# A change to a kernel

A Trainium2 kernel in raw Bass. Each change is traced through the code before it is run; then its result is given, and at the end why.

## The inputs

From the reference program:

~~~python
kernel_name = 'mk_macaron_d2_jaxref_r8_79d56a'
~~~

The reference program's inputs, by name, type and shape:

~~~text
L0_attn_x: float32 [16, 256, 128]
L0_attn_Wqkv: float32 [128, 3072]
L0_attn_Wout: float32 [1024, 128]
L0_ffn_router_w: float32 [8, 128]
L0_ffn_w_fc: float32 [8, 512, 128]
L0_ffn_w_proj: float32 [8, 128, 512]
L0_ffn_shared_fc: float32 [512, 128]
L0_ffn_shared_proj: float32 [128, 512]
L1_attn_Wq: float32 [128, 128]
L1_attn_bq: float32 [128]
L1_attn_Wk: float32 [128, 32]
L1_attn_bk: float32 [32]
L1_attn_Wv: float32 [128, 32]
L1_attn_bv: float32 [32]
L1_attn_Wo: float32 [128, 128]
L1_attn_bo: float32 [128]
L1_ffn_centroids: float32 [64, 128]
L1_ffn_expert_biases: float32 [64]
L1_ffn_Ws_up: float32 [128, 64]
L1_ffn_Ws_down: float32 [64, 128]
L1_ffn_W_up: float32 [64, 128, 64]
L1_ffn_W_down: float32 [64, 64, 128]
~~~

## The kernel

This version passes the check below. Parts that the changes do not touch are left out, as marked.

~~~python
from contextlib import ExitStack
import concourse.bass as bass
from concourse import mybir
ALU = mybir.AluOpType
ACT = mybir.ActivationFunctionType
F32 = mybir.dt.float32
F32R = mybir.dt.float32r
BF16 = mybir.dt.bfloat16
U32 = mybir.dt.uint32
AX_X = mybir.AxisListType.X
P = 128
D = 128
TILES = 32
GT = 4
GROUPS = TILES // GT
BT = 2
BATCHES = TILES // BT
N = GT * P
E0, FF0 = 8, 512
E1, FF1, TOPK1 = 64, 64, 8
NC0 = (E0 + 1) * FF0 // P
SH0 = FF0 // P
# ... lines 23 to 25 left out
WINDOW = 64
UPB = 3
LAG = 5
RING = 6
HR = 6
RR = 3
EPS = 1e-5
MASKED = -1e30
PIECE = 768
PHASES = ("F0", "A0", "F0", "F1", "A1", "F1")
ITEMS = {"F0": GROUPS, "F1": GROUPS, "A0": BATCHES, "A1": BATCHES}
class Signal:
    def __init__(self, sem, **per):
        self.sem, self.per = sem, per
    def at(self, ph, it, k):
        base = sum(self.per.get(q, 0) * ITEMS[q] for q in PHASES[:ph])
        return it * self.per.get(PHASES[ph], 0) + (base + k)
    def past(self, ph, it, k):
        return not isinstance(it, int) or it * self.per[PHASES[ph]] + k > 0
POOL_LO = (5, 8, 11, 14, 16, 18, 20, 22, 24, 28)
class Attention:
    def __init__(self, kind, heads_a_chunk, dh, jobs):
        self.kind, self.heads_a_chunk, self.dh = kind, heads_a_chunk, dh
        self.rows = P // heads_a_chunk
        self.chunks = HEADS // heads_a_chunk
        self.group = 2 * heads_a_chunk
        self.scale = dh ** -0.5
        self.jobs = jobs
        assert len(jobs) % 2 == 0
    def before(self, item, index):
        back = 0
        while item >= -1:
            index -= 2
            if index < 0:
                index += len(self.jobs)
                back += 1
                item = {3: 2, 2: 1, 1: 1, 0: -1, -1: -2}[item]
                if item == -2:
                    return None
            _, name, number = self.jobs[index]
            if (item not in (-1, 0) or name in NEXT) and (item < 2 or name not in NEXT):
                return back, name, number
HEADS = 16
NEXT = ("XT", "QK", "V")
A0 = Attention("A0", 2, DH0, [
    (3, "XT", 0), (5, "QK", 0), (7, "Y", 0), (7, "QK", 1), (8, "QK", 2), (9, "QK", 3), (10, "V", 0),
    (11, "QK", 4), (11, "V", 1), (12, "QK", 5), (13, "QK", 6), (13, "V", 2), (14, "QK", 7), (15, "V", 3)])
A1 = Attention("A1", 4, DH1, [
    (3, "XT", 0), (5, "QK", 0), (7, "Y", 0), (8, "QK", 1), (10, "QK", 2), (11, "QK", 3), (13, "V", 0), (14, "V", 1)])
TURN_LAG = 4
PV_LAG = 5
O_LAG = 6
PR = 8
def late(u, lag, it, par, first):
    h = u - lag
    if 0 <= h < HEADS:
        return it, par, h
    if h < 0 and not first:
        return it - 1, 1 - par, h + HEADS
    return None
def steps(last):
    return range(HEADS + (O_LAG if last else 0))
def build(nc, x_in, w0_in, router_in, wqkv_in, wout_in, w1_in, cent_in, bias1_in, const_in, sel_in,
          wa1_in, bqk1_in, wo1_in, brow1_in, out):
    with ExitStack() as ctx:
        def sem(name):
            return ctx.enter_context(nc.semaphore(name))
        at = {"byte": 0}
        def place(name, shape, dt, region=None):
            size = 4 if dt in (F32, F32R, U32) else 2
            for n in shape[1:]:
                size *= n
            size = (size + 31) // 32 * 32
            where = region if region is not None else at
            t = nc.alloc_sbuf_tensor_at(name, shape, dt, offset=where["byte"])
            where["byte"] += size
            assert where["byte"] <= where.get("end", 224 * 1024), name
            return t
        A_START, A_SIZE = 1280, NC0 * 256 * 4 * 2
        B_START, B_SIZE = A_START + A_SIZE, NC1 * 256 * 4 * 2 + 4096
        at["byte"] = B_START + B_SIZE
        def region_a():
            return {"byte": A_START, "end": A_START + A_SIZE}
        def region_b():
            return {"byte": B_START, "end": B_START + B_SIZE}
# ... lines 111 to 134 left out
        def ffn_scratch(tag, r):
            return {
                "r": place("r" + tag, [P, RR, N], F32, r),
                "h": place("h" + tag, [P, HR, N], F32, r),
                "hhi": place("hhi" + tag, [P, RING, N], F32R, r),
                "hlo": place("hlo" + tag, [P, RING, N], F32R, r),
            }
# ... lines 142 to 157 left out
        ra = region_a()
# ... lines 159 to 169 left out
        e_w = place("e_w", [P, GT, E1], F32, ra)
        e_s = place("e_s", [P, 4, GT], F32, ra)
        e_cw = place("e_cw", [P, GT, E1], F32, ra)
        e_r1 = place("e_r1", [P, GT, E1], F32, ra)
        e_r2 = place("e_r2", [P, GT, E1], F32, ra)
        parts = place("parts", [P, GT, 2, 3, 32], BF16, ra)
        rb = region_b()
        wqkv_hi = place("wqkv_hi", [P, 3 * HEADS * DH0], F32R, rb)
        wqkv_lo = place("wqkv_lo", [P, 3 * HEADS * DH0], F32R, rb)
        wout = place("wout", [P, 8, D], F32, rb)
        ra = dict(after_consts)
        wa1_hi = place("wa1_hi", [P, 1024 + P], F32R, ra)
        wa1_lo = place("wa1_lo", [P, 1024 + P], F32R, ra)
        wo1 = place("wo1", [P, KV1, D], F32, ra)
        brow1 = place("brow1", [1, P + D + P], F32, ra)
        bqk1 = place("bqk1", [P, 16], F32, ra)
        lo_row = place("lo_row", [P, 4], F32, ra)
        qk_t = place("qk_t", [P, 2, 2, 256], F32, ra)
        qk_h = place("qk_h", [P, 2, 2, 256], F32R, ra)
        qk1 = place("qk1", [P, 2, 4, 2, 256], F32R, ra)
        v1 = place("v1", [P, 2, BT, P], F32, ra)
        ot1 = place("ot1", [P, 4, 256], F32, ra)
        MASKEDS = {"A0": place("masked0", [P, 2, 320], F32, rb), "A1": place("masked1", [P, 2, 320], F32, ra)}
        PTS = {"A0": place("pt0", [P, 4, 384], F32), "A1": place("pt1", [P, 4, 384], F32, ra)}
        PROBS = {"A0": place("probs0", [P, PR, 384], F32, rb), "A1": place("probs1", [P, PR, 384], F32, ra)}
        negmax = place("negmax", [P, PR, BT], F32)
        sums = place("sums", [P, PR, BT], F32)
        rsums = place("rsums", [P, PR, BT], F32)
        v0 = place("v0", [P, 2, BT, HEADS * DH0], F32, rb)
        ot0 = place("ot0", [P, 8, 256], F32, rb)
        qk0 = place("qk0", [P, 2, 8, 2, 256], F32)
        QK = {"A0": qk0, "A1": qk1}
        OT = {"A0": ot0, "A1": ot1}
        bank = [ctx.enter_context(nc.psum_tensor(f"bank{i}", [P, 512], F32)) for i in range(8)]
        MISC = 6
        def acc_bank(par):
            return bank[3 + 4 * par]
# ... lines 207 to 220 left out
        carried = sem("carried")
        def carry(eng):
            eng.sem_inc(carried, 1)
        var_ready = Signal(sem("var_ready"), F0=1, F1=1, A0=1, A1=1)
# ... lines 225 to 229 left out
        xt_lo = Signal(sem("xt_lo"), F0=1, F1=1, A0=1, A1=1)
# ... lines 231 to 244 left out
        def wait_lo(eng, ph, it, c):
            nch = NC0 if PHASES[ph] == "F0" else NC1
            if c < 0:
                it, c = it - 1, c + nch
            if isinstance(it, int) and it < 0:
                return
            if PHASES[ph] == "F1" and c in POOL_LO:
                eng.wait_ge(lo_pool.sem, lo_pool.at(ph, it, POOL_LO.index(c) + 1))
            else:
                others = sum(q < c for q in POOL_LO) if PHASES[ph] == "F1" else 0
                eng.wait_ge(lo_ready.sem, lo_ready.at(ph, it, c + 1 - others))
        down_done = Signal(sem("down_done"), F0=NC0, F1=NC1)
        xe_ready = Signal(sem("xe_ready"), F0=E0)
        xe_turned = Signal(sem("xe_turned"), F0=E0)
        xe_hi = Signal(sem("xe_hi"), F0=E0)
        xe_lo = Signal(sem("xe_lo"), F0=E0)
        cb_done = Signal(sem("cb_done"), F1=NC1 - 1)
        scores = Signal(sem("scores"), A0=HEADS, A1=HEADS)
        masked_ready = Signal(sem("masked_ready"), A0=HEADS, A1=HEADS)
        exp_done = Signal(sem("exp_done"), A0=HEADS, A1=HEADS)
        p_turned = Signal(sem("p_turned"), A0=HEADS, A1=HEADS)
        pt_ready = Signal(sem("pt_ready"), A0=HEADS, A1=HEADS)
        pv_done = Signal(sem("pv_done"), A0=HEADS, A1=HEADS)
        rsum_ready = Signal(sem("rsum_ready"), A0=HEADS, A1=HEADS)
        p_ready = Signal(sem("p_ready"), A0=HEADS, A1=HEADS)
        qk_done = Signal(sem("qk_done"), A0=8, A1=4)
        qk_ready = Signal(sem("qk_ready"), A0=8, A1=4)
        qk_parts = Signal(sem("qk_parts"), A1=4)
        v_done = Signal(sem("v_done"), A0=4, A1=2)
        v_ready = Signal(sem("v_ready"), A0=4, A1=2)
        ot_ready = Signal(sem("ot_ready"), A0=4, A1=2)
        def job_read(a, name):
            return {"XT": xt_lo, "QK": qk_ready if a is A0 else qk_parts, "V": v_ready, "Y": x_added}[name]
        acc_copied = Signal(sem("acc_copied"), F0=1, F1=1)
        y_turned = Signal(sem("y_turned"), F0=1, F1=1)
        y_done = Signal(sem("y_done"), A0=1, A1=1)
        x_added = Signal(sem("x_added"), F0=1, F1=1, A0=1, A1=1)
        pieces = []
        def add_pieces(dram, hi, lo, cols):
            first = len(pieces)
            for c in range(0, cols, PIECE):
                n = min(PIECE, cols - c)
                pieces.append((dram[:, c:c + n], hi[:, c:c + n], lo[:, c:c + n], n))
            return first, len(pieces)
        def flat(t):
            return t[:].rearrange("p c k -> p (c k)")
        P0 = add_pieces(w0_in, flat(w0hi), flat(w0lo), NC0 * 256)
        PA0 = add_pieces(wqkv_in, wqkv_hi[:], wqkv_lo[:], 3 * HEADS * DH0)
        P1 = add_pieces(w1_in, flat(w1hi), flat(w1lo), NC1 * 256)
        PA1 = add_pieces(wa1_in, wa1_hi[:], wa1_lo[:], 1024 + P)
        PIECES = {PHASES.index(kind): p for kind, p in (("F0", P0), ("A0", PA0), ("F1", P1), ("A1", PA1))
                  if kind in PHASES}
        CPP = PIECE // 256
        block = ctx.enter_context(nc.Block())
        def items(eng, ph, item):
            n = ITEMS[PHASES[ph]]
            item(0, 0, True, False)
            with eng.Fori(0, n // 2 - 1) as k:
                item(2 * k + 1, 1, False, False)
                item(2 * k + 2, 0, False, False)
            item(n - 1, 1, False, True)
        def enter(eng, ph):
            if ph:
                eng.wait_ge(phase_done, 4 * ph)
        def leave(eng):
            eng.drain().then_inc(phase_done, 1)
        @block.sync
        def _(sp):
            xv = x_in.rearrange("b (u p) d -> p (b u) d", p=P)
            ov = out.rearrange("b (u p) d -> p (b u) d", p=P)
            sp.dma_start(x[:, 0:GT, :], xv[:, 0:GT, :]).then_inc(dma_x0, 16)
            sp.dma_start(ident[:], const_in[:, 256:384]).then_inc(dma_const, 16)
            sp.dma_start(router[:, 0:8], router_in).then_inc(dma_const, 16)
            sp.dma_start(router[:, 8:72], cent_in).then_inc(dma_const, 16)
            sp.dma_start(mask[:], const_in[:, 384:704]).then_inc(dma_const, 16)
            sp.dma_start(iota8[:], const_in[:, 704:712]).then_inc(dma_const, 16)
            for i, (dram, _, _, n) in enumerate(pieces):
                if i == PA0[0]:
                    sp.wait_ge(phase_done, 4 * PHASES.index("A0"))
                    sp.dma_start(wout[:], wout_in.rearrange("(c p) d -> p c d", p=P)).then_inc(dma_wout, 16)
                if i == P1[0]:
                    sp.wait_ge(phase_done, 4 * PHASES.index("F1"))
                    sp.dma_start(sel[:], sel_in[0:96, 0:2048].rearrange("p (c k) -> p c k", c=16)).then_inc(dma_sel, 16)
                    sp.dma_start(ident_b[:], sel_in[:, 2048:2176]).then_inc(dma_sel, 16)
                    sp.dma_start(e_bias[:], bias1_in.rearrange("(a e) -> a e", a=1).broadcast_to([P, E1])).then_inc(dma_sel, 16)
                if i == PA1[0]:
                    sp.wait_ge(phase_done, 4 * PHASES.index("A1"))
                    sp.dma_start(wo1[:], wo1_in.rearrange("(c p) d -> p c d", p=P)).then_inc(dma_a1, 16)
                    sp.dma_start(bqk1[:], bqk1_in[:, 0:16]).then_inc(dma_a1, 16)
                    sp.dma_start(lo_row[:], bqk1_in[:, 16:20]).then_inc(dma_a1, 16)
                    sp.dma_start(brow1[:], brow1_in).then_inc(dma_a1, 16)
                if i >= 2:
                    sp.wait_ge(w_lo, i - 1)
                sp.dma_start(stage[:, i % 2, 0:n], dram).then_inc(dma_stage[i % 2], 16)
                if i == 1:
                    for g in range(1, GROUPS):
                        sp.dma_start(x[:, GT * g:GT * g + GT, :], xv[:, GT * g:GT * g + GT, :]).then_inc(dma_x, 16)
            for q in range(4):
                sp.wait_ge(x_added.sem, x_added.at(len(PHASES) - 1, 2 * q + 1, 1))
                sp.dma_start(ov[:, 8 * q:8 * q + 8, :], x[:, 8 * q:8 * q + 8, :]).then_inc(dma_out, 16)
            sp.wait_ge(dma_out, 64)
        @block.gpsimd
        def _(pool):
            nc.gpsimd.memset(phalf[:], 0.5).then_inc(consts_made, 1)
            nc.gpsimd.memset(nhalf[:], -0.5).then_inc(consts_made, 1)
            pool.wait_ge(consts_made, 2)
            def piece_hi(i):
                _, hi, _, n = pieces[i]
                pool.wait_ge(dma_stage[i % 2], 16 * (i // 2 + 1))
                nc.gpsimd.tensor_scalar(hi, stage[:, i % 2, 0:n], 1.0, 1.0, ALU.mult, ALU.mult).then_inc(w_hi, 1)
            def rstd_of(ph, it, tiles):
                pool.wait_ge(var_ready.sem, var_ready.at(ph, it, 1))
                nc.gpsimd.tensor_tensor(rstd[:, 0:tiles], var[:, 0:tiles], nhalf[:, 0:tiles],
                                        ALU.pow).then_inc(rstd_ready.sem, 1)
            def sqrt_of(ph, it):
                pool.wait_ge(gate_dve.sem, gate_dve.at(ph, it, 14))
                nc.gpsimd.tensor_tensor(g_sq[:].rearrange("p t k -> p (t k)"), g_w[:].rearrange("p t k -> p (t k)"),
                                        phalf[:, 0:8], ALU.pow).then_inc(gate_sqrt.sem, 1)
            def gated_x(ph, it, par, e):
                if e == 0:
                    pool.wait_ge(gate_dve.sem, gate_dve.at(ph, it, gate_dve.per["F0"]))
                if xe_turned.past(ph, it, e - 1):
                    pool.wait_ge(xe_turned.sem, xe_turned.at(ph, it, e - 1))
                carry(pool)
                for j in range(GT):
# ... lines 370 to 372 left out
            def f0_item(ph):
                def item(it, par, first, last):
                    for c in range(NC0):
# ... lines 376 to 387 left out
                        s = (par * NC0 + c)
                        pool.wait_ge(h_ready.sem, h_ready.at(ph, it, c + 1))
                        if down_done.past(ph, it, c + 1 - RING):
                            pool.wait_ge(down_done.sem, down_done.at(ph, it, c + 1 - RING))
                        carry(pool)
                        nc.gpsimd.tensor_scalar(f0["hhi"][:, s % RING, :], f0["h"][:, s % HR, :], 1.0, 1.0,
                                                ALU.mult, ALU.mult).then_inc(hi_ready.sem, 1)
                return item
            def f1_item(ph):
                def item(it, par, first, last):
                    if first and ph in PIECES:
                        for i in range(P1[0] + 2, P1[1]):
                            piece_hi(i)
                    for c in range(NC1):
                        if c == 7 and not last:
                            rstd_of(ph, it + 1, GT)
                        if c in POOL_LO:
                            lo_of_pool(ph, it, par, c)
                return item
            def lo_of_pool(ph, it, par, c):
                s = par * NC1 + c
                pool.wait_ge(hi_ready.sem, hi_ready.at(ph, it, c + 1))
                nc.gpsimd.tensor_tensor(f1["hlo"][:, s % RING, :], f1["h"][:, s % HR, :],
                                        f1["hhi"][:, s % RING, :].bitcast(F32), ALU.subtract).then_inc(lo_pool.sem, 1)
            def attention_item(ph):
                def item(it, par, first, last):
                    for u in range(HEADS):
                        if u == 0 and not last:
                            rstd_of(ph, it + 1, BT)
                        norm_of(ph, it, u)
                return item
            def norm_of(ph, it, u):
                pool.wait_ge(rsum_ready.sem, rsum_ready.at(ph, it, u + 1))
                carry(pool)
                for t, keys in enumerate((slice(0, 128), slice(192, 384))):
                    p = PROBS[PHASES[ph]][:, u % PR, keys]
                    ins = nc.gpsimd.tensor_scalar(p, p, rsums[:, u % PR, t:t + 1], 1.0, ALU.mult, ALU.mult)
                ins.then_inc(p_ready.sem, 1)
            for ph, kind in enumerate(PHASES):
                enter(pool, ph)
                if ph in PIECES:
                    piece_hi(PIECES[ph][0])
                    piece_hi(PIECES[ph][0] + 1)
                if kind in ("F0", "F1"):
                    rstd_of(ph, 0, GT)
                    if kind == "F0":
                        sqrt_of(ph, 0)
                    items(pool, ph, f0_item(ph) if kind == "F0" else f1_item(ph))
                else:
                    rstd_of(ph, 0, BT)
                    nc.gpsimd.memset(PROBS[kind][:, :, 128:192], 0.0).then_inc(probs_zeroed, 1)
                    for i in range(PIECES[ph][0] + 2, PIECES[ph][1]):
                        piece_hi(i)
                    items(pool, ph, attention_item(ph))
                leave(pool)
        @block.scalar
        def _(act):
            def xt_hi_of(ph, it, par, tiles):
                n = tiles * P
                act.wait_ge(xn_turned.sem, xn_turned.at(ph, it, 1))
                nc.scalar.activation(xthi[:, par, 0:n], bank[MISC][:, 0:n], ACT.Copy).then_inc(xt_hi.sem, 1)
            def acc_out(ph, it, par):
                act.wait_ge(down_done.sem, down_done.at(ph, it + 1, 0))
                if y_turned.past(ph, it, 0):
                    act.wait_ge(y_turned.sem, y_turned.at(ph, it, 0))
                nc.scalar.activation(acc_sb[:], acc_bank(par)[:], ACT.Copy).then_inc(acc_copied.sem, 1)
            def gate_exp_of(ph, it):
                act.wait_ge(gate_dve.sem, gate_dve.at(ph, it, 2))
                nc.scalar.activation(g_x[:], g_e[:], ACT.Exp).then_inc(gate_exp.sem, 1)
            def gate_sig_of(ph, it):
                act.wait_ge(logits_read.sem, logits_read.at(ph, it, 1))
                nc.scalar.activation(e_sig[:], bank[MISC][:, 0:GT * E1].rearrange("p (t e) -> p t e", t=GT),
                                     ACT.Sigmoid).then_inc(gate_sig.sem, 1)
            def cwt_of(ph, it, par):
                act.wait_ge(cw_turned.sem, cw_turned.at(ph, it, 1))
                nc.scalar.activation(cwt[:, par, :, :].rearrange("p h n -> p (h n)"),
                                     bank[MISC][0:96, :].bitcast(BF16), ACT.Copy).then_inc(cwt_ready.sem, 1)
            def xe_hi_of(ph, it, e):
                act.wait_ge(xe_turned.sem, xe_turned.at(ph, it, e + 1))
                used = SH0 + SH0 * (e - 1)
                if e >= 2:
                    act.wait_ge(up_done.sem, up_done.at(ph, it, used))
                elif up_done.past(ph, it, 0):
                    act.wait_ge(up_done.sem, up_done.at(ph, it, 0) - (1 - e) * SH0)
                nc.scalar.activation(xehi[:, e % 2, :], bank[4 + e % 2][:], ACT.Copy).then_inc(xe_hi.sem, 1)
            def act_of(ph, it, par, c, func, f, nch):
                s = par * nch + c
                act.wait_ge(up_done.sem, up_done.at(ph, it, c + 1))
                if h_ready.past(ph, it, c + 1 - RR):
                    act.wait_ge(h_ready.sem, h_ready.at(ph, it, c + 1 - RR))
                nc.scalar.activation(f["r"][:, s % RR, :], bank[s % UPB][:], func).then_inc(act_done.sem, 1)
            def square_of(ph, it, par, c):
                s = par * NC0 + c
                act.wait_ge(act_done.sem, act_done.at(ph, it, c + 1))
                wait_lo(act, ph, it, c - HR)
                nc.scalar.activation(f0["h"][:, s % HR, :], f0["r"][:, s % RR, :], ACT.Square).then_inc(h_ready.sem, 1)
# ... lines 484 to 503 left out
            def hi_of(ph, it, par, c):
                s = par * NC1 + c
                act.wait_ge(h_ready.sem, h_ready.at(ph, it, c + 1))
                if down_done.past(ph, it, c + 1 - RING):
                    act.wait_ge(down_done.sem, down_done.at(ph, it, c + 1 - RING))
                nc.scalar.activation(f1["hhi"][:, s % RING, :], f1["h"][:, s % HR, :], ACT.Copy).then_inc(hi_ready.sem, 1)
# ... lines 510 to 527 left out
            def exp_of(ph, it, par, u):
                act.wait_ge(masked_ready.sem, masked_ready.at(ph, it, u + 1))
                if p_turned.past(ph, it, u + 1 - PR):
                    act.wait_ge(p_turned.sem, p_turned.at(ph, it, u + 1 - PR))
                for t in range(BT):
                    masked = MASKEDS[PHASES[ph]]
                    src = masked[:, u % 2, 0:128] if t == 0 else masked[:, u % 2, 128:320]
                    dst = PROBS[PHASES[ph]][:, u % PR, slice(0, 128) if t == 0 else slice(192, 384)]
                    ins = nc.scalar.activation(dst, src, ACT.Exp, bias=negmax[:, u % PR, t:t + 1], scale=-1.0,
                                               accum_out=sums[:, u % PR, t:t + 1])
                ins.then_inc(exp_done.sem, 1)
            def job_act(ph, a, it, par, name, i):
                b = bank[6 + [j[1:] for j in a.jobs].index((name, i)) % 2]
                if name == "XT":
                    act.wait_ge(xn_turned.sem, xn_turned.at(ph, it, 1))
                    if v_done.past(ph, it - 1, 0):
                        act.wait_ge(v_done.sem, v_done.at(ph, it - 1, 0))
                        act.wait_ge(qk_done.sem, qk_done.at(ph, it - 1, 0))
                    nc.scalar.activation(xthi[:, par, 0:256], b[:, 0:256], ACT.Copy).then_inc(xt_hi.sem, 1)
                if name == "QK":
                    act.wait_ge(qk_done.sem, qk_done.at(ph, it, i + 1))
                    if a is A0 and scores.past(ph, it - 1, 0):
                        act.wait_ge(scores.sem, scores.at(ph, it - 1, 0))
                    if a is A0:
                        nc.scalar.activation(qk0[:, par, i, :, :].rearrange("p w n -> p (w n)"), b[:],
                                             ACT.Copy).then_inc(qk_ready.sem, 1)
                    else:
                        if qk_ready.past(ph, it, i - 1):
                            act.wait_ge(qk_ready.sem, qk_ready.at(ph, it, i - 1))
                        for w in range(2):
                            src, col = b[:, 256 * w:256 * w + 256], 2 * i + w
                            nc.scalar.activation(qk_h[:, i % 2, w, :], src, ACT.Identity, bias=bqk1[:, col:col + 1])
                            ins = nc.scalar.activation(qk_t[:, i % 2, w, :], src, ACT.Identity,
                                                       bias=bqk1[:, 8 + col:9 + col], scale=lo_row[:, w:w + 1])
                        ins.then_inc(qk_parts.sem, 1)
                if name == "V":
                    act.wait_ge(v_done.sem, v_done.at(ph, it, i + 1))
                    if pv_done.past(ph, it - 1, 0):
                        act.wait_ge(pv_done.sem, pv_done.at(ph, it - 1, 0))
                    if a is A0:
                        half, t = divmod(i, 2)
                        nc.scalar.activation(v0[:, par, t, 512 * half:512 * half + 512], b[:], ACT.Copy).then_inc(v_ready.sem, 1)
                    else:
                        nc.scalar.activation(v1[:, par, i, :], b[:, 0:P], ACT.Copy).then_inc(v_ready.sem, 1)
            def o_out(ph, a, it, k):
                act.wait_ge(pv_done.sem, pv_done.at(ph, it, a.group * (k + 1)))
                if k == 0 and y_done.past(ph, it, 0):
                    act.wait_ge(y_done.sem, y_done.at(ph, it, 0))
                nc.scalar.activation(OT[a.kind][:, 2 * k:2 * k + 2, :].rearrange("p c n -> p (c n)"),
                                     bank[4 + k % 2][:], ACT.Copy).then_inc(ot_ready.sem, 1)
            def attention_item(ph, a):
                def item(it, par, first, last):
                    for u in steps(last):
                        if u < HEADS:
                            exp_of(ph, it, par, u)
                        out_of = late(u, O_LAG, it, par, first)
                        if out_of and (out_of[2] + 1) % a.group == 0:
                            o_out(ph, a, out_of[0], out_of[2] // a.group)
                        for step, name, i in a.jobs:
                            if step == u and name in NEXT and not last:
                                job_act(ph, a, it + 1, 1 - par, name, i)
                return item
            for ph, kind in enumerate(PHASES):
                enter(act, ph)
                if kind in ("A0", "A1"):
                    a = A0 if kind == "A0" else A1
                    if a is A1:
                        act.wait_ge(dma_a1, 64)
                    for _, name, i in a.jobs:
# ... lines 597 to 609 left out
        def _(dve):
            def piece_lo(i):
                _, hi, lo, n = pieces[i]
                dve.wait_ge(w_hi, i + 1)
                nc.vector.tensor_tensor(lo, stage[:, i % 2, 0:n], hi.bitcast(F32), ALU.subtract).then_inc(w_lo, 1)
            def stats_of(ph, it, tiles, step):
                if step == 0:
                    for j in range(tiles):
# ... lines 618 to 628 left out
            def xn_of(ph, it, par, tiles):
                dve.wait_ge(rstd_ready.sem, rstd_ready.at(ph, it, 1))
                for j in range(tiles):
                    ins = nc.vector.tensor_scalar(xn[:, par, j, :], x[:, bass.ds(it * tiles + j, 1), :].rearrange("p a d -> p (a d)"),
                                                  mv[:, j, 0:1], rstd[:, j:j + 1], ALU.subtract, ALU.mult)
                ins.then_inc(xn_ready.sem, 1)
            def xt_lo_of(ph, it, par, tiles, b=None):
                n = tiles * P
                b = bank[MISC] if b is None else b
                dve.wait_ge(xt_hi.sem, xt_hi.at(ph, it, 1))
                nc.vector.tensor_tensor(xtlo[:, par, 0:n], b[:, 0:n], xthi[:, par, 0:n].bitcast(F32),
                                        ALU.subtract).then_inc(xt_lo.sem, 1)
            def x_add(ph, it):
                dve.wait_ge(y_turned.sem, y_turned.at(ph, it, 1))
                xs = x[:, bass.ds(it * GT, GT), :].rearrange("p t d -> p (t d)")
                nc.vector.scalar_tensor_tensor(out=xs, in0=bank[MISC][:], scalar=0.5, in1=xs,
                                               op0=ALU.mult, op1=ALU.add).then_inc(x_added.sem, 1)
            def bc(ap, n):
                return ap.unsqueeze(2).broadcast_to([P, GT, n])
            def gate0(ph, it, par, k):
# ... lines 649 to 655 left out
                if k > 1:
                    dve.wait_ge(step.sem, step.at(ph, it, k - 1))
                lg = bank[MISC][:, 0:GT * E0].rearrange("p (t e) -> p t e", t=GT)
                top, total, inv, den, denc, dinv = (g_s[:, i, :] for i in range(6))
# ... lines 660 to 699 left out
                if k == 2:
                    ins.then_inc(logits_read.sem, 1)
                    ins = nc.vector.tensor_copy(g_s[:, 7, :], top)
                ins.then_inc(step.sem, 1 if k < 17 else 6)
            def gate1(ph, it, par, k):
                step = gate_dve
# ... lines 706 to 709 left out
                if k > 1:
                    dve.wait_ge(step.sem, step.at(ph, it, k - 1))
                lg = bank[MISC][:, 0:GT * E1].rearrange("p (t e) -> p t e", t=GT)
                total, guard, inv = (e_s[:, i, :] for i in range(3))
                def halves(t):
                    return t[:].rearrange("p t (h e) -> p t h e", h=2)
# ... lines 716 to 748 left out
                elif k == 4:
                    ins = nc.vector.tensor_copy(e_s[:, 3, :], e_mx[:, :, 7])
                ins.then_inc(step.sem, 1 if k < 14 else 7)
            def xe_lo_of(ph, it, e):
                dve.wait_ge(xe_hi.sem, xe_hi.at(ph, it, e + 1))
                nc.vector.tensor_tensor(xelo[:, e % 2, :], bank[4 + e % 2][:], xehi[:, e % 2, :].bitcast(F32),
                                        ALU.subtract).then_inc(xe_lo.sem, 1)
            def lo_of(ph, it, par, c, f, nch):
                s = par * nch + c
                dve.wait_ge(hi_ready.sem, hi_ready.at(ph, it, c + 1))
                nc.vector.tensor_tensor(f["hlo"][:, s % RING, :], f["h"][:, s % HR, :], f["hhi"][:, s % RING, :].bitcast(F32),
                                        ALU.subtract).then_inc(lo_ready.sem, 1)
# ... lines 761 to 825 left out
            def mask_of(ph, a, it, par, u):
                dve.wait_ge(scores.sem, scores.at(ph, it, u + 1))
                if exp_done.past(ph, it, u - 1):
                    dve.wait_ge(exp_done.sem, exp_done.at(ph, it, u - 1))
                carry(dve)
                for t in range(BT):
                    cols = slice(0, 128) if t == 0 else slice(128, 320)
                    ins = nc.vector.tensor_tensor_reduce(
                        out=MASKEDS[a.kind][:, u % 2, cols], in0=bank[u % 2][:, cols], in1=mask[:, cols], scale=-a.scale,
                        scalar=3e38, op0=ALU.add, op1=ALU.min, accum_out=negmax[:, u % PR, t:t + 1])
                ins.then_inc(masked_ready.sem, 1)
            def pt_of(ph, it, u):
                dve.wait_ge(p_turned.sem, p_turned.at(ph, it, u + 1))
                if pv_done.past(ph, it, u - 3):
                    dve.wait_ge(pv_done.sem, pv_done.at(ph, it, u - 3))
                nc.vector.tensor_copy(PTS[PHASES[ph]][:, u % 4, :], bank[2 + u % 2][:, 0:384]).then_inc(pt_ready.sem, 1)
            def rsum_of(ph, it, u):
                dve.wait_ge(exp_done.sem, exp_done.at(ph, it, u + 1))
                nc.vector.reciprocal(rsums[:, u % PR, :], sums[:, u % PR, :]).then_inc(rsum_ready.sem, 1)
            def qk_of(ph, it, par, i):
                dve.wait_ge(qk_parts.sem, qk_parts.at(ph, it, i + 1))
                if scores.past(ph, it - 1, 0):
                    dve.wait_ge(scores.sem, scores.at(ph, it - 1, 0))
                for w in range(2):
                    ins = nc.vector.scalar_tensor_tensor(
                        out=qk1[:, par, i, w, :], in0=qk_h[:, i % 2, w, :].bitcast(F32), scalar=lo_row[:, 2 + w:3 + w],
                        in1=qk_t[:, i % 2, w, :], op0=ALU.mult, op1=ALU.add)
                ins.then_inc(qk_ready.sem, 1)
            def y_of(ph, a, it):
                b = bank[6 + [j[1] for j in a.jobs].index("Y") % 2]
                dve.wait_ge(y_done.sem, y_done.at(ph, it, 1))
                xs = x[:, bass.ds(it * BT, BT), :].rearrange("p t d -> p (t d)")
                nc.vector.tensor_tensor(xs, b[:, 0:256], xs, ALU.add).then_inc(x_added.sem, 1)
            def attention_item(ph, a):
                xt_bank = bank[6 + [j[1] for j in a.jobs].index("XT") % 2]
                y_step = [j[0] for j in a.jobs if j[1] == "Y"][0]
                def item(it, par, first, last):
                    for u in steps(last):
                        if u < HEADS:
                            mask_of(ph, a, it, par, u)
                        sum_of = late(u, 1, it, par, first)
                        if sum_of:
                            rsum_of(ph, sum_of[0], sum_of[2])
                        turned = late(u, TURN_LAG, it, par, first)
                        if turned:
                            pt_of(ph, turned[0], turned[2])
                        if not last:
                            if u == 0:
                                for step in range(3):
                                    stats_of(ph, it + 1, BT, step)
                            if u == 2:
                                xn_of(ph, it + 1, 1 - par, BT)
                            if u == 4:
                                xt_lo_of(ph, it + 1, 1 - par, BT, xt_bank)
                            for step, name, i in a.jobs:
                                if a is A1 and name == "QK" and step + 1 == u:
                                    qk_of(ph, it + 1, 1 - par, i)
                        if u == y_step + 1 and not first:
                            y_of(ph, a, it - 1)
                    if last:
                        y_of(ph, a, it)
                return item
            dve.wait_ge(dma_const, 80)
            nc.vector.tensor_copy(rthi[:], router[:]).then_inc(router_split, 1)
            dve.wait_ge(router_split, 1)
            nc.vector.tensor_tensor(rtlo[:], router[:], rthi[:].bitcast(F32), ALU.subtract).then_inc(router_split, 1)
            for ph, kind in enumerate(PHASES):
                enter(dve, ph)
                if ph == 0:
                    dve.wait_ge(dma_x0, 16)
                tiles = GT if kind in ("F0", "F1") else BT
                for step in range(3):
                    stats_of(ph, 0, tiles, step)
                xn_of(ph, 0, 0, tiles)
                if kind in ("A0", "A1"):
                    a = A0 if kind == "A0" else A1
                    xt_lo_of(ph, 0, 0, tiles, bank[6 + [j[1] for j in a.jobs].index("XT") % 2])
                else:
                    xt_lo_of(ph, 0, 0, tiles)
# ... lines 905 to 907 left out
                if kind in ("A0", "A1"):
                    for i in range(PIECES[ph][0] + 2, PIECES[ph][1]):
                        piece_lo(i)
                    if a is A1:
                        dve.wait_ge(dma_a1, 64)
                        for i in range(a.chunks):
# ... lines 914 to 926 left out
        def _(pe):
            def three(o, whi, wlo, vhi, vlo, start=True, stop=True):
                nc.tensor.matmul(o, whi, vhi, start=start, stop=False)
                nc.tensor.matmul(o, whi, vlo, start=False, stop=False)
                return nc.tensor.matmul(o, wlo, vhi, start=False, stop=stop)
            def turn_xn(ph, it, par, tiles):
                pe.wait_ge(xn_ready.sem, xn_ready.at(ph, it, 1))
                if x_added.past(ph, it - 1, 0):
                    pe.wait_ge(x_added.sem, x_added.at(ph, it - 1, 0))
                if PHASES[ph] == "F1" and cwt_ready.past(ph, it, 0):
                    pe.wait_ge(cwt_ready.sem, cwt_ready.at(ph, it, 0))
                for j in range(tiles):
                    mm = nc.tensor.transpose(bank[MISC][:, j * P:(j + 1) * P], xn[:, par, j, :], ident[:])
                mm.then_inc(xn_turned.sem, 1)
            def route(ph, it, par, first_col, ne):
                pe.wait_ge(xt_lo.sem, xt_lo.at(ph, it, 1))
                cols = slice(first_col, first_col + ne)
                for j in range(GT):
                    o = bank[MISC][:, j * ne:(j + 1) * ne]
                    tok = slice(j * P, (j + 1) * P)
                    mm = three(o, xthi[:, par, tok], xtlo[:, par, tok], rthi[:, cols], rtlo[:, cols])
                mm.then_inc(logits.sem, 1)
            def turn_xe(ph, it, e):
                pe.wait_ge(xe_ready.sem, xe_ready.at(ph, it, e + 1))
                if xe_lo.past(ph, it, e - 1):
                    pe.wait_ge(xe_lo.sem, xe_lo.at(ph, it, e - 1))
                for j in range(GT):
                    mm = nc.tensor.transpose(bank[4 + e % 2][:, j * P:(j + 1) * P], xe[:, e % 2, j, :], ident[:])
                mm.then_inc(xe_turned.sem, 1)
# ... lines 956 to 964 left out
            def turn_acc(ph, it, prepared):
                pe.wait_ge(acc_copied.sem, acc_copied.at(ph, it, 1))
                pe.wait_ge(logits_read.sem, logits_read.at(ph, prepared, 1))
                if PHASES[ph] == "F1":
                    pe.wait_ge(cwt_ready.sem, cwt_ready.at(ph, prepared, 1))
                for j in range(GT):
                    mm = nc.tensor.transpose(bank[MISC][:, j * P:(j + 1) * P], acc_sb[:, j * P:(j + 1) * P], ident[:])
                mm.then_inc(y_turned.sem, 1)
            def up(ph, it, par, c, nch, whi, wlo, vhi, vlo):
                s = par * nch + c
                if act_done.past(ph, it, c + 1 - UPB):
                    pe.wait_ge(act_done.sem, act_done.at(ph, it, c + 1 - UPB))
                three(bank[s % UPB][:], whi[:, c, 0:128], wlo[:, c, 0:128], vhi, vlo).then_inc(up_done.sem, 1)
            def down(ph, it, par, c, nch, whi, wlo, f):
                s = par * nch + c
                wait_lo(pe, ph, it, c)
                if c == 0 and acc_copied.past(ph, it, -1):
                    pe.wait_ge(acc_copied.sem, acc_copied.at(ph, it, -1))
                three(acc_bank(par)[:], whi[:, c, 128:256], wlo[:, c, 128:256], f["hhi"][:, s % RING, :],
                      f["hlo"][:, s % RING, :], start=(c == 0), stop=(c == nch - 1)).then_inc(down_done.sem, 1)
            def lagged_down(ph, it, par, c, first, nch, whi, wlo, f):
                if c >= LAG:
                    down(ph, it, par, c - LAG, nch, whi, wlo, f)
                elif not first:
                    down(ph, it - 1, 1 - par, nch + c - LAG, nch, whi, wlo, f)
            def tail(ph, it, par, nch, whi, wlo, f):
                if PHASES[ph] == "F1":
                    cb(ph, it, par, nch - 1)
                for c in range(nch - LAG, nch):
                    down(ph, it, par, c, nch, whi, wlo, f)
                turn_acc(ph, it, it)
# ... lines 996 to 1022 left out
            def cb(ph, it, par, c):
                if c == 1:
                    pe.wait_ge(cwt_ready.sem, cwt_ready.at(ph, it, 1))
                if h_ready.past(ph, it, c - 1):
                    pe.wait_ge(h_ready.sem, h_ready.at(ph, it, c - 1))
                half, j = divmod(c - 1, 16)
                nc.tensor.matmul(bank[4 + (c - 1) % 2][:], sel[:, j, :], cwt[:, par, half, :],
                                 start=True, stop=True).then_inc(cb_done.sem, 1)
# ... lines 1031 to 1052 left out
            def job_pe(ph, a, item_kind, it, par, name, i, here):
# ... lines 1054 to 1066 left out
                if name == "QK":
                    if i == 0:
                        pe.wait_ge(xt_lo.sem, xt_lo.at(ph, it, 1))
                    for w in range(2):
                        if a is A0:
# ... lines 1072 to 1101 left out
            def scores_of(ph, a, it, par, u):
                c, r = divmod(u, a.heads_a_chunk)
                if r == 0:
                    pe.wait_ge(qk_ready.sem, qk_ready.at(ph, it, c + 1))
                if masked_ready.past(ph, it, u - 1):
                    pe.wait_ge(masked_ready.sem, masked_ready.at(ph, it, u - 1))
# ... lines 1108 to 1112 left out
            def turn_p(ph, it, u):
                pe.wait_ge(p_ready.sem, p_ready.at(ph, it, u + 1))
                if pt_ready.past(ph, it, u - 1):
                    pe.wait_ge(pt_ready.sem, pt_ready.at(ph, it, u - 1))
                for c in range(3):
                    mm = nc.tensor.transpose(bank[2 + u % 2][:, c * P:(c + 1) * P], PROBS[PHASES[ph]][:, u % PR, c * P:(c + 1) * P], ident[:])
                mm.then_inc(p_turned.sem, 1)
            def pv_of(ph, a, it, par, u):
                k, g = divmod(u, a.group)
                pe.wait_ge(pt_ready.sem, pt_ready.at(ph, it, u + 1))
                if g == 0:
                    pe.wait_ge(v_ready.sem, v_ready.at(ph, it, 2 * (u // 8) + 2 if a is A0 else 2))
                    if ot_ready.past(ph, it, k - 1):
                        pe.wait_ge(ot_ready.sem, ot_ready.at(ph, it, k - 1))
# ... lines 1127 to 1136 left out
            def attention_item(ph, a):
                def item(it, par, first, last):
                    kind = 0 if first else 2 if last else 1
                    for u in steps(last):
                        if u < HEADS:
                            scores_of(ph, a, it, par, u)
                        turned = late(u, TURN_LAG, it, par, first)
                        if turned:
                            turn_p(ph, turned[0], turned[2])
                        summed = late(u, PV_LAG, it, par, first)
                        if summed:
                            pv_of(ph, a, *summed)
                        for step, name, i in a.jobs:
                            if step == u and name in NEXT and not last:
                                job_pe(ph, a, kind, it + 1, 1 - par, name, i, it)
                            if step == u and name not in NEXT and not first:
                                job_pe(ph, a, kind, it - 1, 1 - par, name, i, it)
                    if last:
                        job_pe(ph, a, 3, it, par, "Y", 0, it + 1)
                return item
            pe.wait_ge(router_split, 2)
            for ph, kind in enumerate(PHASES):
                enter(pe, ph)
                if kind in ("A0", "A1"):
# ... lines 1161 to 1163 left out
                    else:
                        pe.wait_ge(dma_a1, 64)
                    pe.wait_ge(probs_zeroed, 1 if a is A0 else 2)
                    for _, name, i in a.jobs:
                        if name in NEXT:
# ... lines 1169 to 1182 left out
def kernel(**inputs):
# ... lines 1184 to 1186 left out
    def f32(name):
        return np.ascontiguousarray(inputs[name])
    def chunks(fc, proj):
        n = fc.shape[0] // P
        up = fc.reshape(n, P, D).transpose(2, 0, 1)
        down = proj.reshape(D, n, P).transpose(2, 1, 0)
        return np.ascontiguousarray(np.concatenate([up, down], axis=2).reshape(P, n * 256))
    fc, proj = f32("L0_ffn_w_fc"), f32("L0_ffn_w_proj")
    w0 = np.concatenate([
        chunks(f32("L0_ffn_shared_fc"), f32("L0_ffn_shared_proj")),
        *[chunks(fc[e], proj[e]) for e in range(E0)]], axis=1)
    up1, down1 = f32("L1_ffn_W_up"), f32("L1_ffn_W_down")
    pad = np.zeros((D, FF1), up1.dtype)
    fc1 = np.concatenate([f32("L1_ffn_Ws_up"), pad, up1.transpose(1, 0, 2).reshape(D, E1 * FF1)], axis=1).T
    proj1 = np.concatenate([f32("L1_ffn_Ws_down"), pad.T, down1.reshape(E1 * FF1, D)], axis=0).T
    w1 = chunks(np.ascontiguousarray(fc1), np.ascontiguousarray(proj1))
    wq, bq = f32("L1_attn_Wq").reshape(D, KV1, 4, 1, DH1), f32("L1_attn_bq").reshape(KV1, 4, 1, DH1)
    wk, bk = f32("L1_attn_Wk").reshape(D, KV1, 1, 1, DH1), f32("L1_attn_bk").reshape(KV1, 1, 1, DH1)
    wa = np.zeros((D, KV1, 2, 4, 4, DH1), np.float32)
    ba = np.zeros((KV1, 2, 4, 4, DH1), np.float32)
    wa[:, :, 0], wa[:, :, 1] = wq, wk
    ba[:, 0], ba[:, 1] = bq, bk
    wv = np.zeros((D, KV1, 32), np.float32)
    wv[:, :, 0:DH1] = f32("L1_attn_Wv").reshape(D, KV1, DH1)
    bv = np.zeros((KV1, 32), np.float32)
    bv[:, 0:DH1] = f32("L1_attn_bv").reshape(KV1, DH1)
    wo = np.zeros((HEADS, 32, D), np.float32)
    wo[:, 0:DH1] = f32("L1_attn_Wo").reshape(HEADS, DH1, D)
    wa1 = np.concatenate([wa.reshape(D, 1024), wv.reshape(D, P)], axis=1)
    is_lo = np.zeros((2, 4, 4, DH1), bool)
    is_lo[0, :, 1::2], is_lo[1, :, 2:4] = True, True
    is_lo = is_lo.reshape(2, P)
    ba = ba.reshape(8, P)
    ba_lo = np.where(np.tile(is_lo, (4, 1)), ba, np.zeros_like(ba))
    bqk1 = np.concatenate([ba, ba_lo, np.where(is_lo, 1, 0), np.where(is_lo, -1, 1)]).astype(np.float32).T.copy()
    brow1 = np.concatenate([np.ones(P, np.float32), f32("L1_attn_bo"), bv.reshape(P)])[None, :]
    const = np.zeros((P, 712), np.float32)
    const[:, 256:384] = np.eye(P)
    q = np.arange(P)[:, None]
    k0 = np.arange(128)[None, :]
    const[:, 384:512] = np.where((k0 <= q) & (k0 > q - WINDOW), 0, MASKED)
    k1 = np.arange(64, 256)[None, :]
    const[:, 512:704] = np.where((k1 <= q + P) & (k1 > q + P - WINDOW), 0, MASKED)
    const[:, 704:712] = np.arange(8)[None, :]
    sel = np.zeros((P, 17, P), np.float32)
    for j in range(16):
        for part in range(3):
            sel[part * 32 + 2 * j, j, 0:64] = 1
            sel[part * 32 + 2 * j + 1, j, 64:128] = 1
    sel[:, 16, :] = np.eye(P)
    import ml_dtypes
    sel = sel.reshape(P, 17 * P).astype(ml_dtypes.bfloat16)
    arrays = {
        "x": f32("L0_attn_x"), "w0": w0, "router": np.ascontiguousarray(f32("L0_ffn_router_w").T),
        "wqkv": f32("L0_attn_Wqkv"), "wout": f32("L0_attn_Wout"), "w1": w1,
        "cent": np.ascontiguousarray(f32("L1_ffn_centroids").T), "bias1": f32("L1_ffn_expert_biases"),
        "const": const, "sel": sel,
        "wa1": wa1, "bqk1": bqk1, "wo1": wo.reshape(HEADS * 32, D), "brow1": brow1,
    }
    nc = bacc.Bacc("TRN2", target_bir_lowering=False, num_devices=1, dynamic_dma_scratch_size=1024)
    aps = [nc.dram_tensor("in_" + n, a.shape, mybir.dt.from_np(a.dtype), kind="ExternalInput").ap()
           for n, a in arrays.items()]
    out = nc.dram_tensor("out_0", arrays["x"].shape, F32, kind="ExternalOutput").ap()
# ... lines 1250 to 1253 left out
~~~

## The check

Each version is built for the chip and then run in the instruction-level simulator with its race detector on. The run must end, and the outputs must be finite and agree with the reference within bounds. A version can fail by a data race, a semaphore race, a deadlock, NaN or inf, wrong values, a read of memory that it has not written, or a refusal by the build. The simulator fills memory that was never written with NaN and refuses most reads of bytes that still belong to an earlier tile.

## Change 1, to the kernel above

~~~diff
--- before.py
+++ after.py
@@ -68,13 +68,14 @@
 HEADS = 16
 NEXT = ("XT", "QK", "V")
 A0 = Attention("A0", 2, DH0, [
-    (3, "XT", 0), (5, "QK", 0), (7, "Y", 0), (7, "QK", 1), (8, "QK", 2), (9, "QK", 3), (10, "V", 0),
+    (3, "XT", 0), (5, "QK", 0), (8, "Y", 0), (8, "QK", 1), (9, "QK", 2), (10, "QK", 3), (10, "V", 0),
     (11, "QK", 4), (11, "V", 1), (12, "QK", 5), (13, "QK", 6), (13, "V", 2), (14, "QK", 7), (15, "V", 3)])
 A1 = Attention("A1", 4, DH1, [
-    (3, "XT", 0), (5, "QK", 0), (7, "Y", 0), (8, "QK", 1), (10, "QK", 2), (11, "QK", 3), (13, "V", 0), (14, "V", 1)])
-TURN_LAG = 4
-PV_LAG = 5
-O_LAG = 6
+    (3, "XT", 0), (5, "QK", 0), (8, "Y", 0), (9, "QK", 1), (11, "QK", 2), (13, "QK", 3), (14, "V", 0), (15, "V", 1)])
+SUM_LAG = 2
+TURN_LAG = 5
+PV_LAG = 7
+O_LAG = 8
 PR = 8
 def late(u, lag, it, par, first):
     h = u - lag
@@ -182,8 +183,9 @@
         wa1_lo = place("wa1_lo", [P, 1024 + P], F32R, ra)
         wo1 = place("wo1", [P, KV1, D], F32, ra)
         brow1 = place("brow1", [1, P + D + P], F32, ra)
-        bqk1 = place("bqk1", [P, 16], F32, ra)
+        bqk1 = place("bqk1", [P, 8], F32, ra)
         lo_row = place("lo_row", [P, 4], F32, ra)
+        qk_v = place("qk_v", [P, 2, 2, 256], F32, ra)
         qk_t = place("qk_t", [P, 2, 2, 256], F32, ra)
         qk_h = place("qk_h", [P, 2, 2, 256], F32R, ra)
         qk1 = place("qk1", [P, 2, 4, 2, 256], F32R, ra)
@@ -269,12 +271,13 @@
         p_ready = Signal(sem("p_ready"), A0=HEADS, A1=HEADS)
         qk_done = Signal(sem("qk_done"), A0=8, A1=4)
         qk_ready = Signal(sem("qk_ready"), A0=8, A1=4)
+        qk_value = Signal(sem("qk_value"), A1=4)
         qk_parts = Signal(sem("qk_parts"), A1=4)
         v_done = Signal(sem("v_done"), A0=4, A1=2)
         v_ready = Signal(sem("v_ready"), A0=4, A1=2)
         ot_ready = Signal(sem("ot_ready"), A0=4, A1=2)
         def job_read(a, name):
-            return {"XT": xt_lo, "QK": qk_ready if a is A0 else qk_parts, "V": v_ready, "Y": x_added}[name]
+            return {"XT": xt_lo, "QK": qk_ready if a is A0 else qk_value, "V": v_ready, "Y": x_added}[name]
         acc_copied = Signal(sem("acc_copied"), F0=1, F1=1)
         y_turned = Signal(sem("y_turned"), F0=1, F1=1)
         y_done = Signal(sem("y_done"), A0=1, A1=1)
@@ -330,8 +333,8 @@
                 if i == PA1[0]:
                     sp.wait_ge(phase_done, 4 * PHASES.index("A1"))
                     sp.dma_start(wo1[:], wo1_in.rearrange("(c p) d -> p c d", p=P)).then_inc(dma_a1, 16)
-                    sp.dma_start(bqk1[:], bqk1_in[:, 0:16]).then_inc(dma_a1, 16)
-                    sp.dma_start(lo_row[:], bqk1_in[:, 16:20]).then_inc(dma_a1, 16)
+                    sp.dma_start(bqk1[:], bqk1_in[:, 0:8]).then_inc(dma_a1, 16)
+                    sp.dma_start(lo_row[:], bqk1_in[:, 8:12]).then_inc(dma_a1, 16)
                     sp.dma_start(brow1[:], brow1_in).then_inc(dma_a1, 16)
                 if i >= 2:
                     sp.wait_ge(w_lo, i - 1)
@@ -414,8 +417,21 @@
                     for u in range(HEADS):
                         if u == 0 and not last:
                             rstd_of(ph, it + 1, BT)
+                        for step, name, i in A1.jobs:
+                            if PHASES[ph] == "A1" and name == "QK" and step == u and not last:
+                                parts_of(ph, it + 1, i)
                         norm_of(ph, it, u)
                 return item
+            def parts_of(ph, it, i):
+                pool.wait_ge(qk_value.sem, qk_value.at(ph, it, i + 1))
+                if qk_ready.past(ph, it, i - 1):
+                    pool.wait_ge(qk_ready.sem, qk_ready.at(ph, it, i - 1))
+                carry(pool)
+                nc.gpsimd.tensor_scalar(qk_h[:, i % 2, :, :], qk_v[:, i % 2, :, :], 1.0, 1.0, ALU.mult, ALU.mult)
+                for w in range(2):
+                    ins = nc.gpsimd.tensor_scalar(qk_t[:, i % 2, w, :], qk_v[:, i % 2, w, :], lo_row[:, w:w + 1], 1.0,
+                                                  ALU.mult, ALU.mult)
+                ins.then_inc(qk_parts.sem, 1)
             def norm_of(ph, it, u):
                 pool.wait_ge(rsum_ready.sem, rsum_ready.at(ph, it, u + 1))
                 carry(pool)
@@ -438,6 +454,10 @@
                     nc.gpsimd.memset(PROBS[kind][:, :, 128:192], 0.0).then_inc(probs_zeroed, 1)
                     for i in range(PIECES[ph][0] + 2, PIECES[ph][1]):
                         piece_hi(i)
+                    if kind == "A1":
+                        pool.wait_ge(dma_a1, 64)
+                        for i in range(A1.chunks):
+                            parts_of(ph, 0, i)
                     items(pool, ph, attention_item(ph))
                 leave(pool)
         @block.scalar
@@ -552,14 +572,12 @@
                         nc.scalar.activation(qk0[:, par, i, :, :].rearrange("p w n -> p (w n)"), b[:],
                                              ACT.Copy).then_inc(qk_ready.sem, 1)
                     else:
-                        if qk_ready.past(ph, it, i - 1):
-                            act.wait_ge(qk_ready.sem, qk_ready.at(ph, it, i - 1))
+                        if qk_parts.past(ph, it, i - 1):
+                            act.wait_ge(qk_parts.sem, qk_parts.at(ph, it, i - 1))
                         for w in range(2):
-                            src, col = b[:, 256 * w:256 * w + 256], 2 * i + w
-                            nc.scalar.activation(qk_h[:, i % 2, w, :], src, ACT.Identity, bias=bqk1[:, col:col + 1])
-                            ins = nc.scalar.activation(qk_t[:, i % 2, w, :], src, ACT.Identity,
-                                                       bias=bqk1[:, 8 + col:9 + col], scale=lo_row[:, w:w + 1])
-                        ins.then_inc(qk_parts.sem, 1)
+                            ins = nc.scalar.activation(qk_v[:, i % 2, w, :], b[:, 256 * w:256 * w + 256], ACT.Identity,
+                                                       bias=bqk1[:, 2 * i + w:2 * i + w + 1])
+                        ins.then_inc(qk_value.sem, 1)
                 if name == "V":
                     act.wait_ge(v_done.sem, v_done.at(ph, it, i + 1))
                     if pv_done.past(ph, it - 1, 0):
@@ -863,7 +881,7 @@
                     for u in steps(last):
                         if u < HEADS:
                             mask_of(ph, a, it, par, u)
-                        sum_of = late(u, 1, it, par, first)
+                        sum_of = late(u, SUM_LAG, it, par, first)
                         if sum_of:
                             rsum_of(ph, sum_of[0], sum_of[2])
                         turned = late(u, TURN_LAG, it, par, first)
@@ -878,7 +896,7 @@
                             if u == 4:
                                 xt_lo_of(ph, it + 1, 1 - par, BT, xt_bank)
                             for step, name, i in a.jobs:
-                                if a is A1 and name == "QK" and step + 1 == u:
+                                if a is A1 and name == "QK" and step + 2 == u:
                                     qk_of(ph, it + 1, 1 - par, i)
                         if u == y_step + 1 and not first:
                             y_of(ph, a, it - 1)
@@ -1217,8 +1235,7 @@
     is_lo[0, :, 1::2], is_lo[1, :, 2:4] = True, True
     is_lo = is_lo.reshape(2, P)
     ba = ba.reshape(8, P)
-    ba_lo = np.where(np.tile(is_lo, (4, 1)), ba, np.zeros_like(ba))
-    bqk1 = np.concatenate([ba, ba_lo, np.where(is_lo, 1, 0), np.where(is_lo, -1, 1)]).astype(np.float32).T.copy()
+    bqk1 = np.concatenate([ba, np.where(is_lo, 1, 0), np.where(is_lo, -1, 1)]).astype(np.float32).T.copy()
     brow1 = np.concatenate([np.ones(P, np.float32), f32("L1_attn_bo"), bv.reshape(P)])[None, :]
     const = np.zeros((P, 712), np.float32)
     const[:, 256:384] = np.eye(P)
~~~

### Trace

1. The diff, hunk by hunk.
- The A0 and A1 job tables move steps; `SUM_LAG = 2` is new; TURN/PV/O lags go 4/5/6 to 5/7/8. This touches banks 2 to 7, PROBS, PTS, `sums`, `rsums`, OT.
- `bqk1` shrinks to 8 columns; `qk_v` [P,2,2,256] is added in region A.
- Signal `qk_value` is new; `job_read` for A1 "QK" names it.
- The DMAs load `bqk1` from columns 0:8 and `lo_row` from 8:12.
- GpSimd gains `parts_of`, in the prologue and in A1 items.
- ScalarE writes only `qk_v`, and waits on `qk_parts`.
- VectorE uses `SUM_LAG`, and runs `qk_of` at `step + 2`.
- The host drops `ba_lo`.

2. Does region A still fit? `A_SIZE` = 36·2048 = 73728. From `wa1_hi`: 2·4608 = 9216; `wo1` 2048 (512 rows give KV1 = 4); `brow1` 1536; `bqk1` 32; `lo_row` 32; `qk_v`, `qk_t`, `qk_h` 3·4096 = 12288; `qk1` 16384; `v1` 2048; `ot1` 4096; `masked1` 2560; `pt1` 6144; `probs1` 12288. The sum is 68672, leaving 5056 for whatever precedes `after_consts`. That snapshot is left out. The data that must outlive A1 for the second F1 and arrives on `dma_sel` is `sel` 4096 + `ident_b` 256 + `e_bias` 256 = 4608. If those are all, the total is 73280 with 448 bytes spare. The sum is tight but shows no overflow; it cannot be finished from the printed lines.

3. Do the values still agree? `np.concatenate([ba, ...])` gives 8+2+2 = 12 rows, so columns 8:12 are `is_lo` (2) and the signs (2), matching `lo_row[:, w]` and `lo_row[:, 2 + w]`. ScalarE writes v = acc + bias with column 2i+w in 0..7. GpSimd writes hi = round(v) into F32R and `qk_t` = is_lo·v. `qk_of` gives hi on hi rows and −hi + v on lo rows. The old `qk_t` was is_lo·acc + is_lo·bias, so the result agrees up to rounding.

4. Are the new operands legal? The three GpSimd `tensor_scalar` instructions read and write SBUF only; the PSUM read stays on ScalarE, as the Trainium skill's PSUM page requires. `lo_row[:, w:w + 1]` is a [P,1] scalar. F32R output from this same instruction appears in `piece_hi`. `lo_row` arrives before use: the prologue has `pool.wait_ge(dma_a1, 64)`, equal to four DMAs of 16.

5. Who orders `qk_v`? ScalarE writes slot i%2 after `qk_parts.at(ph, it, i - 1)`. For i=2 the count is 1 in the item, so parts 0 has finished reading slot 0. For i=0 in item t it is 4t−1, so part 2 of the previous item is done; for i=1 it is 4t, part 3 done. GpSimd reads after `qk_value.at(ph, it, i + 1)`. The increment sits on the second of two ScalarE activations; that queue is strict FIFO.

6. Is `qk_h`/`qk_t` reuse still guarded, since ScalarE lost its `qk_ready` wait? The wait moved with the writer: `parts_of` has `qk_ready.at(ph, it, i - 1)`, hence `qk_of` i−2 has finished reading. `qk_parts` is incremented only by the last of three GpSimd instructions. The skill's GPSIMD page warns that consecutive instructions do not synchronise the cores; here each instruction reads `qk_v`, which none of the three writes, and each core does its own partitions in order, so completion of the last on all cores covers the first two.

7. Is the PSUM bank released correctly? Within A1 "QK", only ScalarE reads `b`, and `qk_value` follows both reads. It has A1=4, like the index. Job order in both tables is unchanged, so bank parity (index % 2) and `before` predecessors are unchanged. `job_pe` is partly left out.

8. Can `parts_of` deadlock GpSimd? At A1 step 5 it waits for QK0 of the next item before `norm_of(5)`. ScalarE step 5 needs PE step 5, which turns head 0: `p_ready` 1, already given. At step 9 GpSimd first finishes norm 8, which needs `rsum_of(8)` at VectorE step 10; then parts 1; `qk_of(1)` is at VectorE step 11. In general parts at s need a sum at step s+1, and the consumer is at s+2. QK3 at 13 is consumed at 15, still below 16. Before `qk_of`, VectorE step 15 does `pt_of(10)`, needing norm 10, which precedes parts at 13. This closes without a cycle.

9. Slot reuse behind ScalarE: QK3 at step 13 needs `qk_parts` 2 of the item, done after VectorE step 10. The prologue runs `parts_of(0, 0..3)` after all `piece_hi`; part 2 needs `qk_ready` 1 from VectorE. The prologue lines of VectorE and ScalarE are partly left out, though the printed order (xt_lo, pieces, `dma_a1`, loop over chunks) suits it.

10. Are the rings long enough for the new lags?
- PROBS, PR=8: `exp_of(u)` waits `p_turned` u−7, so head u−8 is turned, at PE step u−3. That implies its `p_ready` and `rsum_ready`, which protects `sums`, and then `rsums` through `exp_done`. `mask_of` waits for `exp_done` u−1, protecting `negmax`.
- PTS, 4 slots: `pt_of(h)` runs at step h+5 and waits for PV of h−4, at PE step h+3.
- Banks 2/3: `turn_p` waits for `pt_ready` u−1.
All are ordered by waits and reachable.

11. Outputs across items. PV of head 15 falls at step 22, the next item's 6; `o_out` at 23, its 7; Y at 8; `y_of` at 9. A0 QK2 reuses Y's bank at PE step 9 and waits on `x_added`; VectorE step 9 needs scores 9 and turn of head 4, both issued before PE's jobs. The next `o_out` with k=0 is at step 11 (A0) or 15 (A1) and waits for `y_done`. In A0, PV k=1 starts at step 11 and needs the group copied at step 7.

12. The last item: `steps(True)` is 24 steps, so u=23 serves head 15 for `O_LAG`; sums end at 17, turns at 20, PV at 22. GpSimd skips parts with `not last`, matching the QK jobs. Norm 15 of an earlier item waits for VectorE step 1 of the next; `xn_of` there waits for rstd only at step 2. No wait is stranded.

13. V and xt buffers: A1 V1 at step 15 gives `v_ready` 2 before PV head 0 at next step 7. `v1[par]` is guarded by `pv_done.at(ph, it - 1, 0)`, met at step 6. `xthi` reuse still waits on `v_done` and `qk_done`.

14. Weighing: no printed line gives a failure. The riskiest new access is GpSimd's overwrite of `qk_h`/`qk_t`, closed by `pool.wait_ge(qk_ready.sem, qk_ready.at(ph, it, i - 1))`. The residual doubt is region A's unseen prefix, with 5056 bytes available. The forecast is that the version passes.

Verdict before the run: it passes the check (chance of passing: 83 in 100).

### Result

The version passed the check.

## Why change 1 passed

A near version deadlocked:

~~~text
DeadlockException: Deadlock detected!
simulate(): machine quiescent with 11 timeline(s) still parked — deadlock:
  Core 0: DVE waits for PL, PL waits for DVE.
  The program has branches, so an instruction said to be still to come may never run.
  Core 0: DVE is stuck at I-13603 (TensorScalarPtr, kernel.py:868): qk_parts (Sem154) is 4 and must be >= 5. PL I-2890 (TensorScalarPtr, kernel.py:432) would add 1, but comes 6 instructions after I-2882, where PL is stuck; 11 more instructions would add to it.
[cut]
~~~

From that version to this one:

~~~diff
--- before.py
+++ after.py
@@ -418,8 +418,8 @@
                         if u == 0 and not last:
                             rstd_of(ph, it + 1, BT)
+                        for step, name, i in A1.jobs:
+                            if PHASES[ph] == "A1" and name == "QK" and step == u and not last:
+                                parts_of(ph, it + 1, i)
                         norm_of(ph, it, u)
-                        for step, name, i in A1.jobs:
-                            if PHASES[ph] == "A1" and name == "QK" and step + 1 == u and not last:
-                                parts_of(ph, it + 1, i)
                 return item
             def parts_of(ph, it, i):
~~~

The version passes because `parts_of` stands ahead of `norm_of(ph, it, u)`, under `step == u`. GpSimd runs its stream in order, so the parts at step s follow only norm s−1, whose sum VectorE issues at step s+1 (`SUM_LAG = 2`). VectorE asks for the parts at step s+2 (`step + 2 == u`). For QK0, norm 4 needs the sum at step 6, and `qk_of` comes at step 7.

The near version used `step + 1 == u` after the norm. QK0's parts then followed norm 6, which needs the sum of head 6, issued at VectorE step 8. VectorE stops before that, in `qk_of` at step 7.

The message fits: "qk_parts (Sem154) is 4 and must be >= 5" is item 1, i = 0 (1·4 + 0 + 1), the first chunk after the prologue's four. "DVE waits for PL, PL waits for DVE" names the cycle. It does not print what I-2882 is; likely it is where norm 6 waits for `rsum_ready`.

The deciding rule comes from the code: on an in-order queue, the parts must not stand behind a norm whose sum VectorE issues after the `qk_of` that needs them. The simulator's pass does not settle the chip; not run there.

The trace in hindsight. Step 8 decided it: "parts at s need a sum at step s+1, and the consumer is at s+2" is exactly the margin that the near version loses, where the sum moves to s+3. Recounted: QK0 5, 6, 7; QK1 9, 10, 11; QK3 13, 14, 15. The sums 68672, 5056 and 73280 recount.

Step 2 rested on the left-out `after_consts` and a guess at what precedes it; the build settles that the space suffices. Steps 7, 9 and 11 leaned on partly left-out `job_pe`, prologue and `pv_of` lines; the run ended without deadlock or race, which settles those for the simulator.

To carry over. When work moves to another in-order engine between a producer and a consumer, write down for each step which earlier instruction on that engine it stands behind, and check that the consumer's engine issues what that instruction waits for before it waits for the moved work.
